# A change to a kernel

A Trainium2 kernel in Tile. Each change is traced through the code before it is run; then its result is given, and at the end why.

## The inputs

From the reference program:

~~~python
kernel_name = 'mk_pixart_seq_d1_seqx_r4_8f379d'
~~~

The reference program's inputs, by name, type and shape:

~~~text
x: float32 [8, 512, 256]
cond_1024: float32 [8, 256]
ctx_1024: float32 [8, 64, 256]
L0_xcond_ln_gamma: float32 [256]
L0_xcond_ln_beta: float32 [256]
L0_xcond_Wq: float32 [256, 256]
L0_xcond_Wk: float32 [256, 256]
L0_xcond_Wv: float32 [256, 256]
L0_xcond_router_W: float32 [768, 3]
L0_xcond_router_b: float32 [3]
L0_xcond_e_w1: float32 [3, 768, 512]
L0_xcond_e_b1: float32 [3, 512]
L0_xcond_e_w2: float32 [3, 512, 256]
L0_xcond_e_b2: float32 [3, 256]
L0_xcond_gate_w1: float32 [768, 256]
L0_xcond_gate_b1: float32 [256]
L0_xcond_gate_w2: float32 [256, 256]
L0_xcond_gate_b2: float32 [256]
L0_xcond_out_w: float32 [256, 256]
L0_xcond_out_b: float32 [256]
~~~

## The kernel

This version passes the check below. Parts that the changes do not touch are left out, as marked.

~~~python
from contextlib import ExitStack
import concourse.bass as bass
import concourse.tile as tile
from concourse import mybir
from concourse.masks import make_identity
from concourse._compat import with_exitstack
F32 = mybir.dt.float32
AF = mybir.ActivationFunctionType
ALU = mybir.AluOpType
AX = mybir.AxisListType
PSUM = bass.MemoryType.PSUM
@with_exitstack
# ... lines 13 to 36 left out
):
    nc = tc.nc
    P = 128
    B, T, H = x.shape
    CT = context.shape[1]
    E, C3, RH = e_w1.shape
    KH = H // P
    NT = T // P
    RC = RH // P
    NE = E * RC
# ... lines 47 to 49 left out
    ED = E - 1
# ... lines 51 to 53 left out
    const = ctx.enter_context(tc.tile_pool(name="const", bufs=1))
    dram = ctx.enter_context(tc.tile_pool(name="dram", bufs=2, space=bass.MemoryType.DRAM))
    setup = ctx.enter_context(tc.tile_pool(name="setup", bufs=2))
    xpool = ctx.enter_context(tc.tile_pool(name="xpool", bufs=2))
    npool = ctx.enter_context(tc.tile_pool(name="npool", bufs=2))
    work = ctx.enter_context(tc.tile_pool(name="work", bufs=2))
    hpool = ctx.enter_context(tc.tile_pool(name="hpool", bufs=1))
    psum = ctx.enter_context(tc.tile_pool(name="psum", bufs=1, space=PSUM))
    spare = []
    bank_of = {}
    def bank(i, name):
        ps = psum.tile([P, 512], F32, tag=f"b{i}", name=name)
        bank_of[ps.name] = i
        return ps
    def spares(*banks):
        spare[:] = banks
    def misc(name):
        spare.append(spare.pop(0))
        return bank(spare[-1], name)
# ... lines 73 to 82 left out
    TB = 32
    NH = T // 2
    NJ = NH // TB
# ... lines 86 to 92 left out
    def load_x(b):
        x_sb[b] = xpool.tile([P, NT, H], F32, tag="x", name=f"x_{b}")
        j, a = b // 2, b % 2
        if j == 0:
            rows = x[b].rearrange("(t p) d -> p t d", p=P)
# ... lines 98 to 102 left out
    def load_x_blocks(b):
        S["xb", b] = xpool.tile([P, KH, T], F32, tag="xb", name=f"xb_{b}")
# ... lines 105 to 109 left out
    NX = B * CT // P
# ... lines 111 to 125 left out
    rows = scr[:, P : 2 * P]
# ... lines 127 to 162 left out
    w1 = const.tile([P, 2 * KH, R0 + ED], F32, tag="w1", name="w1")
# ... lines 164 to 174 left out
        (a11, a12), (a21, a22) = a
# ... lines 176 to 205 left out
    vT = const.tile([P, KH, B * CT], F32, tag="vT", name="vT")
# ... lines 207 to 223 left out
    def wake(n):
        if not ps_wake:
            ps_wake.append(misc("ps_wake"))
# ... lines 227 to 229 left out
    def small_transposes():
        pt = either("pt_rows")
        nc.tensor.transpose(pt[:, :P], rows, ident)
        nc.vector.tensor_copy(cols, pt[:, :NR])
        nc.gpsimd.tensor_copy(b2T[:, :, :E], b2_c.rearrange("p e k -> p k e"))
        nc.vector.tensor_copy(
            condT[:, :, :B], pt[:, NR : NR + KH * B].rearrange("p (b k) -> p k b", k=KH)
        )
    def context_transposes(d):
        pt = either(f"pt_ctx_{d}").rearrange("p (k b t q) -> p k b t q", k=KH, b=B, t=NX // 2)
        for k in range(KH):
            for t in range(NX // 2):
                nc.tensor.transpose(
                    pt[:, k, :, t, :], ctx_sb[:, d * (NX // 2) + t, k : H : KH], ident
                )
        dst = ctxT.rearrange("p k (b h c) -> p (k b) h c", b=B, h=2)[:, :, d, :]
        src = pt.rearrange("p k b t q -> p (k b) (t q)")
        (nc.scalar.copy if d else nc.vector.tensor_copy)(dst, src)
    def transpose_weights(dst, w_sb, name, evacuate, in_order=False):
        pt = either(f"pt_{name}")
        for k in range(KH):
            for i in range(KH):
                nc.tensor.transpose(
                    pt[:, k * H + i * P : k * H + (i + 1) * P], w_sb[:, i, k * P : (k + 1) * P], ident
                )
        if in_order:
            dst = dst.rearrange("p k (q i) -> p k i q", i=KH)
            pt = pt.rearrange("p (k i q) -> p k i q", k=KH, i=KH)
        else:
            dst = dst.rearrange("p k n -> p (k n)")
        evacuate(dst, pt)
    def project(w_sb, src, evacuate, name, ms=range(KH), parts=1):
        def part(t, h):
            return t.rearrange("p (b h c) -> p b h c", b=B, h=parts)[:, :, h, :]
# ... lines 264 to 272 left out
    def keep_v(m, ps):
        nc.scalar.copy(vT[:, m, :], ps)
    def join_keys():
        ps = either("ps_kq").rearrange("p (m n) -> p m n", n=H)
# ... lines 277 to 282 left out
        nc.scalar.copy(wkqT, ps)
    def keep_m(m, ps):
        ps = ps.rearrange("p (b c) -> p b c", c=CT)
        first = m0[:, m * B : (m + 1) * B]
        nc.scalar.copy(first, ps[:, :, 0])
        nc.vector.tensor_tensor(
            mr[:, m, :, 1:], ps[:, :, 1:], first.unsqueeze(2).to_broadcast([P, B, CT - 1]), ALU.subtract
        )
    rbias = const.tile([P, NP, ED], F32, tag="rbias", name="rbias")
    def row_half(i):
        return slice(i * CT, (i + 1) * CT)
    rbd = dram.tile([2, NP, ED], F32, tag="rbd", name="rbd")
    def router_anchor():
        ps = either("ps_rb")
        for k in range(KH):
            nc.tensor.matmul(
                ps[:ED, :B], rwd[:, 2 * KH + k, :], condT[:, k, :B], start=(k == 0), stop=False
            )
        for k in range(KH):
            nc.tensor.matmul(
                ps[:ED, :B], rw2[:, k, :ED], beta_c[:, k : k + 1].to_broadcast([P, B]),
                start=False, stop=(k == KH - 1),
            )
        dst = rrow.rearrange("e (i j) -> e j i", i=2)
        src = ps[:ED, :B].rearrange("e (j i) -> e j i", i=2)
        nc.scalar.activation(dst, src, AF.Identity, bias=rb_c[:, 0:1])
    def store_router_anchor():
        nc.gpsimd.dma_start(rbd.rearrange("i j e -> e (i j)"), rrow)
    def load_router_column():
        nc.gpsimd.dma_start(
            rw_all.rearrange("p d e -> p (d e)"),
            router_W[:H, :].rearrange("d e -> (d e)").partition_broadcast(P),
        )
        nc.gpsimd.dma_start(gamma_all, ln_gamma.partition_broadcast(P))
    def router_column():
        nc.gpsimd.tensor_tensor(gg, rw_all[:, :, ED], rw_all[:, :, 0], ALU.subtract)
        nc.gpsimd.tensor_tensor(gg, gg, gamma_all, ALU.mult)
    def spread_router_bias():
        for i in range(2):
            nc.gpsimd.dma_start(
                rbias[row_half(i), :, :].rearrange("p j e -> p (j e)"),
                rbd[i].rearrange("j e -> (j e)").partition_broadcast(CT),
            )
    def store_router_rows(j):
        S["vrd", j] = dram.tile([2, ED, CT], F32, tag="vrd", name=f"vrd_{j}")
        for i in range(2):
            nc.gpsimd.dma_start(
                S["vrd", j][i].rearrange("e c -> c e"), S["vw", j][row_half(i), R0:]
            )
    def spread_router_rows(j):
        vrd = S.pop(("vrd", j))
        S["vr", j] = work.tile([P, ED, 2, TB], F32, tag="vr", name=f"vr_{j}", bufs=1)
        for i in range(2):
            nc.gpsimd.dma_start(
                S["vr", j][row_half(i), :, :, :].rearrange("p e g c -> p (e g c)"),
                vrd[i].rearrange("e c -> (e c)").partition_broadcast(CT),
            )
    abias = const.tile([P, NCH, B], F32, tag="abias", name="abias")
    ar = {}
    def anchor_rows(g):
        n = RC if g < E else KH
        ps = (either if g == E else misc)(f"ps_ar_{g}")[:, : n * QB]
# ... lines 345 to 353 left out
    def anchor_columns(g):
        n = RC if g < E else KH
        cs = slice(g * RC, g * RC + n)
        nc.vector.tensor_tensor(
            abias[:, cs, :],
            ar[g].rearrange("p (c b) -> p c b", b=QB)[:, :, :B],
            b1_c[:, cs].unsqueeze(2).to_broadcast([P, n, B]),
            ALU.add,
        )
    w2o = const.tile([P, NE, H], F32, tag="w2o", name="w2o")
    w2s = const.tile([P, 3, NE // 2, P], F32, tag="w2s", name="w2s")
# ... lines 365 to 367 left out
    ow_sb = const.tile([P, KH, H], F32, tag="ow_sb", name="ow_sb")
    gw2_sb = const.tile([P, KH, H], F32, tag="gw2_sb", name="gw2_sb")
    gw2s = const.tile([P, 3, P], F32, tag="gw2s", name="gw2s")
    w2 = {}
    def load_blocks(dst, src):
        for k in range(dst.shape[1]):
            for i in range(P // TB):
                lo = k * P + i * TB
                nc.sync.dma_start(
                    dst[i * TB : (i + 1) * TB, k, :].rearrange("r (j c) -> r j c", c=TB),
                    src[:, lo : lo + TB].rearrange("(j r) c -> r j c", r=TB),
                )
    def late_scratch():
        scr = scratch(1, 1, "scr_wa")
        wa[1], wa[2] = by_k(scr[:, :HK], RH), by_k(scr[:, HK:], RH)
        scr = scratch(0, 2, "scr_w2")
        w2[0], w2[1] = by_k(scr[:, :HK], RH), by_k(scr[:, HK:], RH)
        scr = scratch(1, 2, "scr_w2T")
        w2[2], w2["T"] = by_k(scr[:, :HK], RH), by_k(scr[:, HK:], RH)
    def load_second(e):
        load_blocks(w2[e], e_w2[e])
    def transpose_second(e):
        for k in range(KH):
            nc.vector.transpose(w2["T"][:, k, :], w2[e][:, k, :])
    def second_layer(e):
        w2T = w2["T"]
        for i in range(0, RC, 2):
            ps = misc(f"ps_w2o_{e}_{i}")
            for d in range(2):
                for k in range(KH):
                    nc.tensor.matmul(
                        ps[:, d * H : (d + 1) * H], w2T[:, k, (i + d) * P : (i + d + 1) * P], ow_sb[:, k, :],
# ... lines 400 to 402 left out
            nc.scalar.copy(w2o[:, c : c + 2, :].rearrange("p c n -> p (c n)"), ps)
# ... lines 404 to 410 left out
    def second_bias():
        ps = misc("ps_b2o")[:, : KH * QB]
# ... lines 413 to 422 left out
        for i in range(KH):
            nc.vector.tensor_scalar(
                b2o[:, i, 1:], b2o[:, i, 1:], b2o[:, i, 0:1], None, ALU.subtract
            )
        nc.vector.tensor_tensor(b2o[:, :, 0], b2o[:, :, 0], ob_c, ALU.add)
    S = {}
# ... lines 429 to 432 left out
    def statistics(b, t0, t1):
        j, i = b // 2, b % 2
        if b % 2 == 0 and t0 == 0:
            S["mv", j] = work.tile([P, 2, NT, nc.vector.BN_AGGR_DIM], F32, tag="mv", name=f"mv_{j}")
        for t in range(t0, t1):
            st = work.tile([P, nc.vector.BN_STATS_DIM], F32, tag="st", name=f"st_{b}_{t}")
# ... lines 439 to 441 left out
    def deviation(b):
        aggregate()
        j, i = b // 2, b % 2
        S["sd", b] = work.tile([P, NT], F32, tag="sd", name=f"sd_{b}")
        nc.scalar.activation(S["sd", b], S["mv", j][:, i, :, 1], AF.Sqrt, bias=eps_t)
    def normalize(b, t0=0, t1=NT):
        mv = S["mv", b // 2][:, b % 2]
        if t0 == 0:
            S["rstd", b] = work.tile([P, NT], F32, tag="rstd", name=f"rstd_{b}")
# ... lines 451 to 453 left out
        for t in range(t0, t1):
            nc.vector.tensor_scalar(
                xn[:, t, :], x_sb[b][:, t, :], mv[:, t, 0:1], rstd[:, t : t + 1], ALU.subtract, ALU.mult
            )
        S["xn", b] = xn
    def scale_x(dst, k, src, vector):
        if vector:
            nc.vector.tensor_scalar(
                dst, src, gamma_c[:, k : k + 1], beta_c[:, k : k + 1], ALU.mult, ALU.add
            )
        else:
            nc.scalar.activation(
                dst, src, AF.Identity, bias=beta_c[:, k : k + 1], scale=gamma_c[:, k : k + 1]
            )
    def transpose_x(b, banks):
        S["nxT", b] = npool.tile([P, KH, T], F32, tag="nxT", name=f"nxT_{b}")
        for k in range(KH):
            pt = banks[k](f"pt_x_{b}_{k}")
            for t in range(NT):
# ... lines 473 to 476 left out
    def logits(j):
        if ("lg", j) not in S:
            S["lg", j] = work.tile([P, E, NJ], F32, tag="lg", name=f"lg_{j}")
            nc.gpsimd.memset(S["lg", j][:, 0, :], 0.0)
        return S["lg", j]
    def router_part(b, t0=0, t1=NT):
        j, a = b // 2, b % 2
        lg = logits(j)
        junk = work.tile([P, H], F32, tag="pv", name=f"junk_{b}", bufs=1)
        sums = lg[:, 2, a * NT : (a + 1) * NT]
        if j == 0:
            sums = work.tile([P, NT], F32, tag="ls", name=f"ls_{b}")
        for t in range(t0, t1):
# ... lines 490 to 492 left out
        if j == 0:
            for h in range(2):
                for q in range(NT):
                    nc.gpsimd.tensor_copy(
                        lg[side(a, h), 2, q::NT], sums[q * TB : (q + 1) * TB, 2 * h : 2 * h + 2]
                    )
    def store_x(b):
        j, a = b // 2, b % 2
        if a == 0:
            S["xd", j] = dram.tile([2, T, H], F32, tag="xd", name=f"xd_{j}")
        for i, h in SIDES:
            nc.sync.dma_start(tile_rows(S["xd", j][i], a, h), S["xn", b][side(i, h), :, :])
    def regroup_x(b):
        xg = work.tile([P, KH, T], F32, tag="xg", name=f"xg_{b}", bufs=1)
        load_blocks(xg, S["xd", b // 2][b % 2])
        S["xg", b] = xg
    def transpose_blocks(b):
        xg = S.pop(("xg", b))
        nxT = npool.tile([P, KH, T], F32, tag="nxT", name=f"nxT_{b}")
# ... lines 512 to 515 left out
    def combine_x(j, engine, ts=range(4)):
        b11, b21, b12, b22 = (S["nxT", 2 * j + i][:, k, :] for i in range(2) for k in range(KH))
        if 0 in ts:
            S["T", j] = work.tile([P, 3, T], F32, tag="T", name=f"T_{j}", bufs=1)
        t1, t2, t4 = (S["T", j][:, i, :] for i in range(3))
        t3 = b12
        for i, (dst, p, q) in enumerate(((t1, b12, b11), (t2, b22, t1), (t3, b22, b12), (t4, b21, t2))):
            if i in ts:
                engine.tensor_tensor(dst, p, q, ALU.subtract)
    def scores(j):
        ps = misc(f"ps_s_{j}")
# ... lines 527 to 536 left out
        w = work.tile([P, 2, NJ, TB], F32, tag="w", name=f"w_{j}", bufs=1)
# ... lines 538 to 542 left out
        mx = work.tile([P, NJ], F32, tag="mx", name=f"mx_{j}")
        nc.vector.tensor_reduce(mx, tokens, AX.XY, ALU.max)
        sm = work.tile([P, NJ], F32, tag="sm", name=f"sm_{j}")
        S["sm", j] = sm
        if j == 0:
            nc.vector.tensor_tensor(w, w, by_token(mx), ALU.subtract)
            nc.scalar.activation(w, w, AF.Exp, scale=SCALE)
            return
        nmx = work.tile([P, NJ], F32, tag="nmx", name=f"nmx_{j}")
# ... lines 552 to 557 left out
    def sum_weights(j):
        nc.vector.tensor_reduce(
            S["sm", j], S["w", j].rearrange("p g j c -> p j g c"), AX.XY, ALU.add
        )
    def by_token(a):
        return a.unsqueeze(1).unsqueeze(3).to_broadcast([P, 2, NJ, TB])
    def softmax(j):
        w, sm = S["w", j], S.pop(("sm", j))
        rs = work.tile([P, NJ], F32, tag="rs", name=f"rs_{j}")
        nc.vector.reciprocal(rs, sm)
        nc.vector.tensor_tensor(w, w, by_token(rs), ALU.mult)
    def turn_weights(j):
        wT, w = work.tile([P, T], F32, tag="wT", name=f"wT_{j}", bufs=1), S["w", j]
        S["wT", j] = wT
        nc.vector.transpose(wT, w.rearrange("p g j c -> p (g j c)"))
        for i, h in SIDES:
            nc.vector.transpose(
                wT[side(i, 1 - h), h * NH : (h + 1) * NH],
                w[side(i, h), 1 - h, :, :].rearrange("p j c -> p (j c)"),
            )
    def router_logits(j):
        w, lg, vr = S["w", j], S["lg", j], S["vr", j]
        le = work.tile([P, ED, NJ], F32, tag="le", name=f"le_{j}")
        for e in range(ED):
            pv = work.tile([P, 2, NJ, TB], F32, tag="pv", name=f"pv_{j}_{e}", bufs=1)
            nc.vector.tensor_tensor(
                pv, w, vr[:, e, :, :].unsqueeze(2).to_broadcast([P, 2, NJ, TB]), ALU.mult
            )
            nc.vector.tensor_reduce(
                le[:, e, :], pv.rearrange("p g j c -> p j g c"), AX.XY, ALU.add
            )
        nc.vector.tensor_tensor(
            lg[:, 1:, :], lg[:, 1:, :], rbias[:, j, :].unsqueeze(2).to_broadcast([P, ED, NJ]), ALU.add
        )
        nc.vector.tensor_tensor(lg[:, 1:, :], le, lg[:, 1:, :], ALU.add)
        mx = work.tile([P, NJ], F32, tag="rmx", name=f"rmx_{j}")
        nc.vector.tensor_reduce(mx, lg.rearrange("p e j -> p j e"), AX.X, ALU.max)
        nc.vector.tensor_tensor(
            lg, lg, mx.unsqueeze(1).to_broadcast([P, E, NJ]), ALU.subtract
        )
    def router_exp(j):
        S["ex", j] = work.tile([P, E, NJ], F32, tag="ex", name=f"ex_{j}")
# ... lines 600 to 602 left out
    def router(j):
        ex = S.pop(("ex", j))
        sm = work.tile([P, NJ], F32, tag="rsm", name=f"rsm_{j}")
        nc.vector.tensor_reduce(sm, ex.rearrange("p e j -> p j e"), AX.X, ALU.add)
        rs = work.tile([P, NJ], F32, tag="rrs", name=f"rrs_{j}")
        nc.vector.reciprocal(rs, sm)
        nc.vector.tensor_tensor(
            pr[:, : E * NJ].rearrange("p (e j) -> p e j", j=NJ),
            ex, rs.unsqueeze(1).to_broadcast([P, E, NJ]), ALU.mult,
        )
    def spread_probabilities(j):
        n = E * NJ
        prT = work.tile([P, TB], F32, tag="prT", name=f"prT_{j}", bufs=1)
        nc.vector.transpose(prT, pr)
        pd = dram.tile([len(SIDES), E * NH], F32, tag="pd", name=f"pd_{j}")
        for q, (i, h) in enumerate(SIDES):
# ... lines 619 to 621 left out
        S["pb", j] = work.tile([P, 2, 2, E, NH], F32, tag="pb", name=f"pb_{j}", bufs=1)
# ... lines 623 to 627 left out
    def value_weights(j, g, copy=nc.scalar.copy, whole=True):
        if ("vw", j) not in S:
            S["vw", j] = work.tile([P, R0 + ED], F32, tag="vw", name=f"vw_{j}", bufs=1)
        n0, n1 = (g * RH, (g + 1) * RH) if g < E else (G0, R0 + ED)
        vw = S["vw", j][:, n0:n1]
        ps = misc(f"ps_vw_{j}_{g}")[:, : n1 - n0]
        for k in range(KH):
            nc.tensor.matmul(
                ps,
                vT[:, k, j * 2 * CT : (j + 1) * 2 * CT],
                w1[:, KH + k, n0:n1],
                start=(k == 0),
                stop=(k == KH - 1),
            )
# ... lines 642 to 651 stand in the diff
    U, Z, Y = {}, {}, {}
    last_half, finished = {}, {}
    def product(ps, lhsT, rhs, start=False):
        return nc.tensor.matmul(ps, lhsT, rhs, start=start, stop=True, skip_group_check=not start)
    def half_product(ps, lhsT, rhs, half, start=False):
        prior_half, prior = last_half.get(ps.name, (half, None))
        if prior_half == half or start:
            ins = product(ps, lhsT, rhs, start)
        else:
            tag = bank_of[ps.name]
            if tag not in finished:
                finished[tag] = [tc.alloc_semaphore(f"half_{tag}"), 0]
            finished[tag][1] += 1
            prior.then_inc(finished[tag][0])
            group = f"half_{tag}_{finished[tag][1]}"
            tc.add_to_no_dep_group(group, prior.ins)
            tc.no_tile_sem_insts.add(prior.ins.name)
            nc.tensor.wait_ge(*finished[tag])
            ins = product(ps, lhsT, rhs, start)
            tc.declare_fence(ins.ins, group=group)
        last_half[ps.name] = half, ins
    def read_bank(ps):
        last_half.pop(ps.name, None)
    def fresh(j, e):
        for n, y, z in zip(PAIRS[e], (4, 6), Z_BANKS[e]):
            Y[n], Z[n] = bank(y, f"ps_y_{j}_{n}"), bank(z, f"ps_z_{j}_{n}")
    def evidence(j, groups, W=None):
        todo = []
        for n, new in groups:
            c = 2 * GROUPS[n]
            for i, ps in ((0, Y[n] if new else U[n]), (1, Z[n])):
                todo.append((ps, i, c + (i if new else 1 - i), new))
        if W is not None:
            c = 2 * GROUPS[0]
            todo[:0] = [(Y[0], 0, c, False), (Z[0], 1, c, False)]
# ... lines 687 to 693 stand in the diff
        c = 2 * GROUPS[n] + d
        return S["h", i, c // RC][:, c % RC, :]
    def silu(j, n, i, d, src=None):
        c = 2 * GROUPS[n] + d
        h = chunk(n, i, d)
        nc.scalar.activation(
            h, h if src is None else src, AF.Silu, bias=abias[:, c, 2 * j + i : 2 * j + i + 1]
        )
    def add(n, i, d, part):
        h = chunk(n, i, d)
        nc.vector.tensor_tensor(h, h, part, ALU.add)
    def keep_part(n, i, d, part):
        nc.scalar.copy(chunk(n, i, d), part)
    def hidden(j, q, k, i):
        return S["h", i, 2 * q // RC][:, (2 * q + k) % RC, :]
    def nx_operands(j, n, which):
        q = GROUPS[n]
        c = 2 * q
        A, Bx, T_ = S["nxT", 2 * j], S["nxT", 2 * j + 1], S["T", j]
        def a(k, d):
            return w1[:, k, (c + d) * P : (c + d + 1) * P]
        dst, lhsT, rhs = {
            1: (U, a(0, 0), A[:, 0, :]),
            2: (Y, a(1, 0), A[:, 1, :]),
# ... lines 718 to 723 left out
        return dst[n], lhsT, rhs
    def nx_product(j, n, which, start=False):
        product(*nx_operands(j, n, which), start=start)
# ... lines 727 to 735 left out
    def weigh_chunk(j, m, i, d):
        q = GROUPS[m]
        if d is None:
            b12 = hidden(j, q, 0, 1)
            nc.vector.tensor_tensor(b12, b12, hidden(j, q, 0, 0), ALU.subtract)
# ... lines 741 to 743 left out
    def gate_layer(j, steps):
        n = 0
        for i in range(2):
            for k in range(KH):
                S["hg", i, k] = hpool.tile([P, T], F32, tag=f"hg{i}{k}", name=f"hg_{2 * j + i}_{k}")
        U[n], Z[n], Y[n] = (bank(i, f"ps_{u}_{j}_{n}") for i, u in ((0, "u"), (2, "z"), (3, "y")))
# ... lines 750 to 754 left out
        spares(7, 5)
        nx_product(j, n, 5, True)
        keep_part(n, 1, 1, Z[n])
        for step in steps.get("gate first", ()):
# ... lines 759 to 762 left out
        for step in steps.get("gate early", ()):
            step()
        nx_product(j, n, 3)
        for step in steps.get("gate", ()):
            step()
        nx_product(j, n, 7)
        add(n, 1, 1, U[n])
        for step in steps.get("gate end", ()):
# ... lines 771 to 773 left out
        W = bank(1, f"ps_w_{j}")
        fresh(j, 0)
        evidence(j, [(m, True) for m in PAIRS[0]], W=W)
        add(n, 0, 0, Y[n])
        add(n, 1, 0, Z[n])
        add(n, 1, 1, W)
        silu(j, n, 0, 0)
    def finish_groups(j, groups):
        for n in groups:
            silu(j, n, 0, 1, U[n])
            if n:
                add(n, 1, 0, Z[n])
# ... lines 786 to 788 left out
    def expert_layer(j, e, steps):
        a, b = PAIRS[e]
        def run(point):
            for step in steps.get((e, point), ()):
                step()
        if e:
            finish_groups(j, PAIRS[e - 1])
        run("S")
        for i in range(2):
            S["h", i, e] = h_tile(i, e, f"h_{2 * j + i}_{e}")
        U[a] = bank(3, f"ps_u_{j}_{a}")
# ... lines 800 to 803 left out
        U[b] = bank(1, f"ps_u_{j}_{b}")
# ... lines 805 to 811 left out
        if e > 1 or e and j:
            weigh(j, 4)
            run("W")
            weigh(j, 1)
        spares(*Z_BANKS[1 - e % 2])
        nx_product(j, a, 2)
        add(a, 0, 0, Y[a])
        nx_product(j, a, 5)
        keep_part(a, 1, 1, Z[a])
        run("A")
# ... lines 822 to 827 left out
        add(b, 0, 0, Y[b])
# ... lines 829 to 831 left out
        spares(*Z_BANKS[1 - e % 2], 4, 6)
        run("B")
        for n in (a, b):
            nx_product(j, n, 7)
            add(n, 1, 1, U[n])
        for n in (a, b):
            weigh_early(n)
        run("C")
        if e:
            weigh(j, 6 if j or e > 1 else 10)
        for n in (a, b):
            silu(j, n, 1, 1)
            weigh_rest(n)
        for n in (a, b):
            nx_product(j, n, 3)
        run("D")
        for n in (a, b):
            nx_product(j, n, 4)
        if e + 1 < E:
            fresh(j, e + 1)
# ... lines 852 to 857 stand in the diff
        "P1.1 Z.1 | w11.0 s00.0 s11.0",
        "P4.0 Z.2 | st0.0",
        "U.0 P1.1 | st0.1 st0.2",
        "P5.2 Z.0 | k00.1 st0.3",
        "P1.2 P4.0 | k11.2 a10.0",
        "P2.3 P5.1 | st1.0 s10.0 st1.1 s01.0",
        "Y.2 P1.2 | st1.2",
        "P2.1 V.2 | st1.3 k00.2 g0 dev",
        "P6.1 P2.2 | g1",
        "P1.3 P3.2 | a00.2",
        "P6.2 P6.1 | g2 g3",
        "P3.2 P1.3 | k10.1 nm0.0",
        "Y.1 P5.3 | nm0.1 k00.3 nm0.2",
        "P5.1 Z.3 | nm0.3 xd0 s00.2 nm1.0 nm1.1",
        "Y.3 P6.2 | k11.1 nm1.2 nm1.3 xd1 xb0 xg xb1",
        "P7.1 P2.1 | w00.2 k10.2 lg0.0",
        "P5.3 P2.3 | a10.2",
        "P6.3 P7.1 | a00.1 s10.2 a00.3 k11.3",
        "P7.2 V.1 | a11.1 s00.1",
        "P1.4 P6.3 | w10.2 s00.3 w00.1",
        "Y.4 P7.2 | s11.1 w00.3 k10.3",
        "P1.6 P1.4 | a11.2",
        "U.1 P3.3 | w11.1 s11.2 lg0.1 k00.4",
        "P4.1 V.3 | w11.2",
        "U.2 P1.6 | lg0.2 lg0.3",
        "P4.2 P4.1 | lg1.0 k00.6 lg1.1",
        "P6.4 P3.1 | s01.1 lg1.2 lg1.3",
        "P7.3 P4.2 | w01.1",
        "P3.1 P6.4 | df.2 s01.2",
        "P6.6 P7.3 | w01.2 k10.4 a10.1",
        "P3.3 P5.6 | a11.3 s10.1",
        "P1.5 P6.6 | a10.3 s11.3 w10.1",
        "P7.4 Z.6 | s10.3 w11.3 k10.6",
        "P2.4 P1.5 | w10.3",
        "P4.3 P5.5 | df.1 k00.5 df.3",
        "U.3 P2.4 |",
        "P5.6 Z.5 | a00.4",
        "P6.5 P4.3 | s00.4 k11.6 w00.4",
        "P7.6 Z.4 | s01.3",
        "P5.5 P6.5 | w01.3",
        "P2.5 P7.6 | k10.5 k11.5",
        "Y.5 P3.6 | a11.6",
        "Y.6 P7.4 | s11.6 w11.6",
        "P7.5 P5.4 |",
        "P4.6 V.5 |",
        "P5.4 P7.5 |",
        "U.6 P3.5 | k11.4 a11.5",
        "P2.6 V.6 | a11.4 s11.5 s11.4 w11.5",
        "P3.5 P2.5 | w11.4",
        "P4.5 V.4 | a10.5",
        "U.5 P2.6 | a00.5 s10.5 s00.5",
        "U.4 P3.4 | w10.5 a00.6",
        "P4.4 P4.5 | w00.5 s00.6",
        "P3.6 P4.6 | df.5 s01.5 w00.6",
        "P3.4 P4.4 | s01.6 a10.6",
# ... lines 913 to 923 left out
    def half_layers(j):
        W = {}
        banks_of = {"U": U, "V": Z, "Y": Y, "Z": Z, "W": W}
        def target(kind, n):
            role = kind[0] if kind[0] != "P" else nx_role(kind)
            dst = banks_of[role]
            key = f"{'Z' if role == 'V' else role}.{n}"
            fresh_ = (n or role == "W") and (j, key) not in opened
            if fresh_:
                opened.add((j, key))
                dst[n] = bank(HOME[key], f"ps_{key[0].lower()}_{j}_{n}")
            return dst, fresh_
        def nx_role(kind):
            return {"2": "Y", "3": "Z", "5": "Z"}.get(kind[1], "U")
        def half(token, k):
            kind, n = token.split(".")
            n = int(n)
            dst, start = target(kind, n)
            rows = row_half(k)
            if kind[0] == "P":
                ps, lhsT, rhs = nx_operands(j, n, int(kind[1]))
                half_product(ps, lhsT[rows, :], rhs[rows, :], k, start)
# ... lines 946 to 952 stand in the diff
            "vw": lambda: value_differences(j, 1),
            "r": lambda: (router(j), spread_probabilities(j)),
            "xb0": lambda: load_x_blocks(2 * j),
            "xb1": lambda: load_x_blocks(2 * j + 1),
            **{f"g{n}": lambda n=n: gate_differences(j, (n,)) for n in range(4)},
        }
        ahead = {
            "dev": lambda: [deviation(b0 + i) for i in range(2)],
            "xd0": lambda: store_x(b0),
            "xd1": lambda: store_x(b0 + 1),
            "xg": lambda: regroup_x(b0),
        }
        by_tile = {"st": statistics, "nm": normalize, "lg": router_part}
        def step(token):
# ... lines 967 to 969 left out
            if token in ahead or token[:2] in by_tile:
                if j + 1 == NP:
                    return
                if token in ahead:
                    ahead[token]()
                    return
                i, t = int(token[2]), int(token[4])
                by_tile[token[:2]](b0 + i, t, t + 1)
# ... lines 978 to 988 left out
            elif kind == "w11" and not n:
                add(n, 1, 1, W[0])
                read_bank(W[0])
            elif kind[0] == "w":
                weigh_chunk(j, n, i, d)
            elif kind[0] == "a":
                part = {(0, 0): Y, (1, 1): U, (1, 0): Z}[i, d][n]
                add(n, i, d, part)
                read_bank(part)
            elif kind == "s01":
# ... lines 999 to 1006 left out
        for slot in SLOTS:
            products, steps = slot.split("|")
            for k, token in enumerate(products.split()):
                half(token, k)
# ... lines 1011 to 1014 left out
    def gate_differences(j, steps=range(4)):
        (b11, b12), (b21, b22) = [[S["hg", i, k] for i in range(2)] for k in range(2)]
        if 0 in steps:
            gate_sums[j] = [
                work.tile([P, T], F32, tag=tag, name=f"g_{name}_{j}", bufs=n)
                for name, tag, n in (("t2", "r21", 1), ("t3", "yb", 2), ("t4", "yb", 2))
            ]
        t2, t3, t4 = gate_sums[j]
        todo = ((b12, b12, b11), (t2, b22, b12), (t3, t2, b11), (t4, b21, t2))
        for n in steps:
            dst, p, m = todo[n]
            nc.vector.tensor_tensor(dst, p, m, ALU.subtract)
    def outputs(j, steps):
        last = j == NP - 1
        def run(point):
            for step in steps.get(point, ()):
                step()
# ... lines 1032 to 1034 left out
        def scratch_x(tag):
            return work.tile([P, T], F32, tag=tag, name=f"g_{tag}_{j}", bufs=1)
        def gate(k, i, src, part=None):
            if part is not None:
                nc.vector.tensor_tensor(hg[k][i], src, part, ALU.add)
                src = hg[k][i]
            nc.scalar.activation(hg[k][i], src, AF.Sigmoid, bias=gb2_c[:, k : k + 1])
        t2, t3, t4 = gate_sums.pop(j)
        g1, g2, g22 = scratch_x("r11"), scratch_x("r12"), scratch_x("r22")
        u, z, y = (bank(i, f"ps_g{n}_{j}") for n, i in (("u", 0), ("z", 2), ("y", 4)))
        product(u, gw[0][0], b11, start=True)
        product(z, gw2s[:, S1, :], b12, start=True)
# ... lines 1047 to 1050 left out
        nc.scalar.copy(g1, u)
        nc.scalar.copy(g22, z)
        spares(6, 7, 4)
        product(y, gw[0][1], b21, start=True)
        product(u, gw2s[:, S2, :], t2)
        nc.scalar.copy(g2, u)
        finish_silu()
        gate(0, 0, g1, y)
        product(z, gw2s[:, S4, :], b22)
        gate(0, 1, g2, z)
        product(u, gw[1][0], t3)
        gate(1, 1, g22, u)
        run("begin")
        weigh_last()
        run("gate")
        NQ = NE // 2
# ... lines 1067 to 1074 stand in the diff
        def subtract(dst, other):
            (k, i), (k2, i2), (k3, i3) = dst, *other
            for e in range(E):
                d, p, m = (
                    S["h", ii, e].rearrange("p (q k) t -> p q k t", k=2)[:, :, kk, :]
                    for kk, ii in ((k, i), (k2, i2), (k3, i3))
                )
                nc.vector.tensor_tensor(d, p, m, ALU.subtract)
        def bias_sum(role, i, row):
            r = work.tile([P, T], F32, tag=role, name=f"{role}_{j}", bufs=1)
            nc.scalar.activation(
                by_side(r), pb[:, row, :, 1, :], AF.Identity, bias=b2o[:, i, 0:1],
                scale=b2o[:, i, 1:2],
            )
            for e in range(2, E):
                nc.vector.scalar_tensor_tensor(
                    by_side(r), pb[:, row, :, e, :], b2o[:, i, e : e + 1], by_side(r), ALU.mult, ALU.add
                )
            return r
        def keep(r, ps):
            nc.vector.tensor_tensor(r, r, ps, ALU.add)
        def store(yb, i, row, ts, queues):
            rows_out = out[2 * j + row, ts, :].rearrange("(j r) c -> r j c", r=TB)
            for m in range(P // TB):
                lo = i * P + m * TB
                queues[m % len(queues)].dma_start(
                    rows_out[:, :, lo : lo + TB],
                    yb[m * TB : (m + 1) * TB, ts].rearrange("r (j c) -> r j c", c=TB),
                )
        def finish(r, ps, i, row):
            yb = work.tile([P, T], F32, tag="yb", name=f"yb_{2 * j + row}_{i}")
            nc.vector.tensor_tensor(r, r, ps, ALU.add)
            nc.vector.tensor_tensor(r, r, S["hg", row, i], ALU.mult)
            nc.vector.transpose(yb, r)
            nc.gpsimd.tensor_tensor(yb, yb, S["xb", 2 * j + row][:, i, :], ALU.add)
            store(yb, i, row, slice(0, T), (nc.sync,))
        def finish_early(r, i, row):
            xb = S["xb", 2 * j + row][:, i, :]
            yb = work.tile([P, T], F32, tag="yb", name=f"yb_{2 * j + row}_{i}")
            nc.vector.transpose(yb, xb)
            nc.vector.tensor_tensor(r, r, S["hg", row, i], ALU.mult)
            nc.vector.tensor_tensor(r, r, yb, ALU.add)
# ... lines 1117 to 1120 left out
        def finish_late(r, ps, i, row):
            g = gated(ps, i, row, slice(0, T))
            nc.vector.tensor_tensor(r, r, g, ALU.add)
            nc.vector.transpose(g, r)
            store(g, i, row, slice(0, T), (nc.sync,))
        r11, r22, r12, r21 = (
            bias_sum(f"r{i + 1}{row + 1}", i, row) for i, row in ((0, 0), (1, 1), (0, 1), (1, 0))
        )
        ug = u
        u, y, z = (bank(i, f"ps_{n}2_{j}") for i, n in ((1, "u"), (3, "y"), (5, "z")))
        experts(u, lambda q: a(q, 0, 0), 0, 0, start=True)
        product(ug, gw[1][1], t4)
        gate(1, 0, ug)
        keep(r11, u)
        run("P1")
        experts(z, combo(S1), 0, 1, start=True)
        subtract((0, 1), ((1, 1), (0, 1)))
        keep(r22, z)
        subtract((0, 0), ((0, 1), (0, 0)))
        run("P5")
        experts(u, combo(S2), 0, 1)
# ... lines 1142 to 1148 stand in the diff
            experts(u, lambda q: a(q, 1, 0), 0, 0)
            finish(r22, u, 1, 1)
            run("P7")
            experts(z, combo(S4), 1, 1)
            finish(r12, z, 0, 1)
            run("P3")
            experts(u, lambda q: a(q, 1, 1), 0, 1)
            finish(r21, u, 1, 0)
            run("P4")
            return
        def turn_rest(r):
            rest = work.tile([P, 2, NT, P], F32, tag="xg", name="rest", bufs=1)
            for n, part in enumerate((S["hg", 0, 0], r)):
                pt = misc(f"pt_rest_{n}")
                for t in range(NT):
                    ts = slice(t * P, (t + 1) * P)
                    nc.tensor.transpose(pt[:, ts], part[:, ts], ident)
                nc.scalar.copy(rest[:, n, :, :].rearrange("p t c -> p (t c)"), pt)
            return rest
        def token_experts(ps, t):
            for q in range(NQ):
                product(ps, hidden(j, q, 1, 0)[:, t * P : (t + 1) * P], a(q, 0, 1), start=q == 0)
        def finish_rows(y, rest, ps, t, queue):
            nc.vector.tensor_tensor(y, ps, rest[:, 0, t, :], ALU.mult)
            nc.vector.tensor_tensor(y, y, rest[:, 1, t, :], ALU.add)
            queue.dma_start(out[2 * j, t * P : (t + 1) * P, :P], y)
        subtract((0, 1), ((1, 0), (0, 1)))
        experts(z, combo(S4), 1, 1)
        finish_early(r11, 0, 0)
        finish_early(r21, 1, 0)
        finish(r12, z, 0, 1)
        experts(u, lambda q: a(q, 1, 0), 0, 0)
        finish(r22, u, 1, 1)
        rest = turn_rest(r11)
        experts(u, lambda q: a(q, 1, 1), 0, 1)
        tokens = [bank(b, f"ps_tokens_{b}")[:, :P] for b in (2, 0, 5, 3)]
        for t in range(NT):
            token_experts(tokens[t], t)
        finish_late(r21, u, 1, 0)
        y = work.tile([P, NT, P], F32, tag="yb", name="y_rows")
        for t in range(NT):
            finish_rows(y[:, t, :], rest, tokens[t], t, nc.sync if t % 2 else nc.scalar)
    with tc.manual_schedule(engines=None):
# ... lines 1192 to 1196 left out
        for d in range(2):
            half = slice(d * NX // 2, (d + 1) * NX // 2)
            nc.sync.dma_start(ctx_sb[:, half, :], ctx_rows[:, half, :])
        nc.sync.dma_start(wv_sb, pairs_of(Wv))
        load_table(AF.Sqrt)
        load_x(0)
        load_x(1)
# ... lines 1204 to 1210 left out
        transpose_weights(wqT, wq_sb, "wq", nc.scalar.copy, True)
# ... lines 1212 to 1215 left out
        statistics(0, 0, NT)
# ... lines 1217 to 1219 left out
        statistics(1, 0, NT)
# ... lines 1221 to 1226 left out
        transpose_x(0, (misc, misc))
        load_router_column()
        value_weights(0, E)
        transpose_x(1, (misc, either))
# ... lines 1231 to 1236 left out
        combine_x(0, nc.vector, (0, 1))
        scores(0)
        anchor_rows(0)
        combine_x(0, nc.gpsimd, (2,))
        router_column()
        spread_router_bias()
        combine_weights(0)
        spread_router_rows(0)
        sum_weights(0)
        softmax(0)
        turn_weights(0)
        late_scratch()
        load_anchor(1)
        load_anchor(2)
        nc.sync.dma_start(ow_sb, rows_of(out_w))
        nc.sync.dma_start(gw2_sb, rows_of(gate_w2))
        load_second(0)
        for j in range(NP):
            within, between = {}, {}
            def put(where, n, step, *args):
                where.setdefault(n, []).append(lambda: step(*args))
            if j == 0:
                put(within, "gate first", value_weights, 0, 0, nc.scalar.copy, False)
                put(within, "gate early", value_differences, 0, 0)
                put(within, "gate early", value_weights, 0, 1, nc.scalar.copy, False)
                put(within, "gate", load_table, AF.Silu)
                put(within, (0, "S"), combine_x, 0, nc.vector, (3,))
                put(within, (0, "S"), value_differences, 0, 1)
                put(within, (0, "S"), router_part, 0)
                put(within, (0, "A"), router_part, 1)
                put(within, (0, "A"), load_x, 2)
                put(within, (0, "A"), load_x, 3)
                put(within, (0, "B"), combine_weights, 1)
                put(within, (0, "B"), combine_weights, 2)
                put(within, (0, "B"), combine_gate)
                put(within, (0, "A"), router_logits, 0)
                put(within, (0, "A"), load_second, 1)
                put(within, (0, "C"), transpose_second, 0)
                put(within, (0, "C"), value_weights, 0, 2)
                put(within, (0, "C"), anchor_rows, 1)
                put(within, (0, "C"), anchor_columns, 1)
                put(within, (0, "C"), anchor_rows, 2)
                put(within, (0, "C"), second_bias)
                put(within, (0, "C"), router_exp, 0)
                put(within, (0, "D"), router, 0)
                put(within, (0, "C"), load_second, 2)
                put(within, (0, "D"), second_layer, 0)
                put(within, (0, "D"), spread_probabilities, 0)
                put(within, (0, "D"), combine_second, 0)
                put(within, (1, "A"), transpose_second, 1)
                put(within, (1, "B"), second_layer, 1)
                put(within, (1, "B"), combine_second, 1)
                put(within, (1, "C"), transpose_second, 2)
# ... lines 1290 to 1306 stand in the diff
                    for b in (b0, b1):
                        put(within, (1, "S"), deviation, b)
                    for b in (b0, b1):
                        put(within, (1, "S"), normalize, b)
                        put(within, (1, "S"), store_x, b)
                    put(within, (1, "C"), regroup_x, b0)
                    put(within, (1, "B"), router_part, b0)
                    put(within, (1, "B"), router_part, b1)
                put(between, "begin", transpose_blocks, b0)
                put(between, "gate", regroup_x, b1)
                put(between, "begin", value_weights, j + 1, E)
# ... lines 1318 to 1331 stand in the diff
            else:
                for e in range(E):
                    expert_layer(j, e, within)
            outputs(j, between)
_INS = ["x", "cond_1024", "ctx_1024"] + [
    "L0_xcond_" + n
    for n in (
        "ln_gamma", "ln_beta", "Wq", "Wk", "Wv", "router_W", "router_b", "e_w1", "e_b1", "e_w2",
        "e_b2", "gate_w1", "gate_b1", "gate_w2", "gate_b2", "out_w", "out_b",
    )
]
_OUTS = [((8, 512, 256), "float32")]
def kernel(**inputs):
    import numpy as _np
    import concourse.bacc as _bacc
# ... lines 1347 to 1355 left out
    for i, (shape, dtype) in enumerate(_OUTS):
# ... lines 1357 to 1363 left out
~~~

## The check

Each version is built for the chip and then run in the instruction-level simulator with its race detector on. The run must end, and the outputs must be finite and agree with the reference within bounds. A version can fail by a data race, a semaphore race, a deadlock, NaN or inf, wrong values, a read of memory that it has not written, or a refusal by the build. The simulator fills memory that was never written with NaN and refuses most reads of bytes that still belong to an earlier tile. Tile gives a tile its slot at its first write; tiles of one tag take their slots in the order in which the code first writes them, while other ready work may be reordered; a deadlock over slots is found when the kernel is built. The race detector takes semaphore waits and drains, with what follows from them, as order. Queue order serves between TensorE's matmuls and transposes, except in the row-tile case below; on another engine it does not order a compute instruction's write after an earlier compute instruction's read, whatever the distance. It also counts as data races, when nothing orders them, two engines on one PSUM bank and 32-partition quadrant, reads included; two matmuls from different row tiles of one tiling mode into one bank and quadrant; and two Pool instructions in which different Q7 cores both read or both write the same 16 partitions, the cores being counted from each operand's start partition. A wait on an engine's compute instruction covers its earlier compute instructions. Most reads of SBUF or PSUM bytes last written under another tensor's name are refused, padding included.

## Change 1, to the kernel above

~~~diff
--- before.py
+++ after.py
@@ -642,10 +642,143 @@
         copy(vw, ps)
         if whole and g < E:
             value_differences(j, g)
+    def values(j, c=0):
+        return S["vw", j] if j < 2 or c >= NE else w1[:, KH + j - 2, :]
     def value_differences(j, g):
-        odd = S["vw", j][CT:, g * RH : (g + 1) * RH]
+        odd = values(j)[CT:, g * RH : (g + 1) * RH]
         odd = odd.rearrange("p (q i c) -> p q i c", i=2, c=P)
         nc.vector.tensor_tensor(odd[:, :, 0, :], odd[:, :, 0, :], odd[:, :, 1, :], ALU.subtract)
+    V = {}
+    def values_together(e, point):
+        pool_add = lambda dst, a, b: nc.gpsimd.tensor_tensor(dst, a, b, ALU.add)
+        pool_sub = lambda dst, a, b: nc.gpsimd.tensor_tensor(dst, a, b, ALU.subtract)
+        def v(j, k):
+            return vT[:, k, j * P : (j + 1) * P]
+        def w(k, g):
+            return w1[:, KH + k, g * RH : (g + 1) * RH]
+        def out(g):
+            return S["vw", 1][:, g * RH : (g + 1) * RH]
+        def home(tag, *names):
+            t = work.tile([P, T], F32, tag=tag, name=f"v_{names[0]}", bufs=2 if tag == "yb" else 1)
+            n = len(names)
+            for m, name in enumerate(names):
+                V[name] = t[:, m * (T // n) : (m + 1) * (T // n)]
+            return t
+        def chain(c, n):
+            V[c] = bank(n, f"ps_v{c}")
+        def add_product(c, lhsT, rhs, start=False):
+            product(V[c], lhsT, rhs, start=start)
+        def single(c, lhsT, rhs, dst):
+            ps = misc(f"ps_v{c}")
+            product(ps, lhsT, rhs, start=True)
+            nc.scalar.copy(dst, ps)
+        def read(c, dst, sign=1):
+            if sign > 0:
+                nc.scalar.copy(dst, V[c])
+            else:
+                nc.scalar.mul(dst, V[c], -1.0)
+        at = e, point
+        if at == (1, "S"):
+            home("yb", "F1")
+            home("r11", "F3")
+            pairs = home("w", "a9", "a1", "a11", "a7").rearrange("p (n c) -> p n c", c=P)
+            home("yb", "na4", "na2", "a5", "a3")
+            home("r21", "G1")
+            t = xpool.tile([P, KH, T], F32, tag="xb", name="v_t")
+            V["t5"], V["t21"] = t[:, 0, :], t[:, 1, :]
+            t = xpool.tile([P, KH, T], F32, tag="xb", name="v_u")
+            V["t6"], V["t22"] = t[:, 0, :], t[:, 1, :]
+            home("r12", "t1")
+            home("r22", "t31")
+            pool_add(V["F1"], w(1, 0), w(1, 1))
+            pool_add(V["F3"], V["F1"], w(0, 0))
+            every = vT[:, :, P:].rearrange("p k (n c) -> p k n c", c=P)
+            pool_sub(pairs[:, :3, :], every[:, 0, :, :], every[:, 1, :, :])
+            pool_sub(V["na4"], v(2, 1), v(3, 1))
+            pool_sub(V["na2"], V["na4"], v(2, 0))
+            pool_sub(V["a3"], V["a1"], V["a11"])
+            pool_add(V["a11"], V["a9"], V["a11"])
+            pool_add(V["a5"], v(1, 1), v(2, 1))
+            pool_add(V["G1"], w(0, 0), w(1, 0))
+            pool_add(V["a7"], v(1, 1), v(2, 0))
+        elif at == (1, "A"):
+            chain("c1", 5)
+            spares(7)
+            add_product("c1", v(3, 1), w(1, 1), True)
+            read("c1", w(1, 1))
+        elif at == (1, "B"):
+            spares(7, 4, 6)
+            add_product("c1", V["na2"], V["F3"])
+            read("c1", V["t21"])
+            pool_add(V["F3"], V["F3"], w(0, 1))
+        elif at == (1, "C"):
+            add_product("c1", V["a1"], V["F1"])
+            read("c1", V["t1"], -1)
+            single("c6", V["a5"], w(1, 2), V["t6"])
+            t = xpool.tile([P, NT, H], F32, tag="x", name="v_x2").rearrange("p t d -> p (t d)")
+            V["F5"], V["Fb"] = t[:, :T], t[:, T:]
+            t = xpool.tile([P, NT, H], F32, tag="x", name="v_x3").rearrange("p t d -> p (t d)")
+            V["G3"], V["G2"] = t[:, :T], t[:, T:]
+            pool_add(V["G2"], w(1, 0), w(1, 2))
+            pool_add(V["G3"], w(0, 0), w(0, 2))
+        elif at == (1, "D"):
+            single("c5", V["na4"], V["G1"], V["t5"])
+            add_product("c1", V["a3"], w(0, 0))
+            read("c1", w(1, 0), -1)
+            pool_add(V["F5"], V["F3"], w(0, 2))
+            pool_sub(V["t21"], V["t21"], V["t5"])
+            pool_add(w(0, 0), V["t1"], V["t5"])
+            pool_add(V["Fb"], V["G2"], V["G3"])
+            t = home("pv", "na8", "na6", "nv2", "na10").rearrange("p (n c) -> p n c", c=P)
+            ahead = vT[:, 0, 2 * P :].rearrange("p (n c) -> p n c", c=P)
+            nc.scalar.mul(t[:, 2:, :], ahead, -1.0)
+            pool_sub(t[:, :2, :], t[:, 2:, :], v(1, 0).unsqueeze(1).to_broadcast([P, 2, P]))
+            pool_sub(V["na10"], V["na10"], V["a9"])
+        elif at == (2, "C"):
+            chain("c3", 6)
+            add_product("c3", V["nv2"], V["F3"], True)
+            read("c3", V["t31"])
+            pool_sub(V["t21"], V["t21"], V["t31"])
+        elif at == (2, "D"):
+            add_product("c3", V["a7"], V["F5"])
+            read("c3", V["t22"])
+            pool_add(V["F5"], V["F5"], w(1, 2))
+            pool_add(V["t22"], V["t22"], V["t6"])
+        elif at == (2, "E"):
+            t = work.tile([P, 3, T], F32, tag="T", name="v_T", bufs=1)
+            V["t33"], V["t4"], V["G5"] = (t[:, n, :] for n in range(3))
+            add_product("c3", V["na8"], w(0, 2))
+            read("c3", V["t33"])
+            pool_add(V["G5"], V["Fb"], w(0, 1))
+            pool_add(V["G3"], V["G3"], w(0, 1))
+        elif at == (E, "begin"):
+            spares(4)
+            chain("c2", 6)
+            add_product("c2", v(1, 1), V["F5"], True)
+            read("c2", out(2))
+            chain("c4", 7)
+            add_product("c4", v(3, 0), w(0, 1), True)
+            read("c4", V["t4"])
+            pool_sub(w(0, 2), V["t22"], out(2))
+            pool_sub(out(2), out(2), V["t33"])
+            pool_add(w(1, 1), w(1, 1), V["t4"])
+            nc.gpsimd.tensor_copy(w(0, 1), V["t21"])
+        elif at == (E, "P1"):
+            add_product("c2", V["na6"], V["Fb"])
+            read("c2", out(1))
+            add_product("c4", V["na10"], V["G5"])
+            read("c4", V["t4"])
+            pool_sub(out(0), V["t33"], out(1))
+            pool_sub(out(1), out(1), V["t4"])
+        elif at == (E, "P5"):
+            spares(4, 6)
+            add_product("c4", V["a9"], V["G3"])
+            read("c4", V["t33"])
+            pool_add(out(0), out(0), V["t33"])
+        elif at == (E, "P6"):
+            add_product("c4", V["a11"], V["G2"])
+            read("c4", w(1, 2), -1)
+            pool_sub(w(1, 2), w(1, 2), w(1, 0))
     GROUPS = (NE // 2, *range(NE // 2))
     PAIRS = [(1 + 2 * e, 2 + 2 * e) for e in range(E)]
     Z_BANKS = ((5, 7), (0, 2), (5, 7))
@@ -687,7 +820,7 @@
             todo[4:4] = [(U[0], 0, c + 1, False), (W, 1, c + 1, True)]
         for ps, i, c, start in todo:
             half = slice(i * CT, (i + 1) * CT)
-            product(ps, S["vw", j][half, c * P : (c + 1) * P], S["wT", j][half, :], start=start)
+            product(ps, values(j, c)[half, c * P : (c + 1) * P], S["wT", j][half, :], start=start)
     def chunk(n, i, d):
         if n == 0:
             return S["hg", i, d]
@@ -852,6 +985,7 @@
             evidence(j, [(m, False) for m in (a, b)] + [(m, True) for m in PAIRS[e + 1]])
         else:
             evidence(j, [(m, False) for m in (a, b)])
+        run("E")
     SLOTS = (
         "Y.0 W.0 | vw",
         "P2.2 P5.2 | r a00.0",
@@ -946,7 +1080,7 @@
                 return
             c = 2 * GROUPS[n] + (k if kind in ("Y", "Z") and n else 1 - k if n else kind in ("U", "W"))
             half_product(
-                dst[n], S["vw", j][rows, c * P : (c + 1) * P], S["wT", j][rows, :], k, start
+                dst[n], values(j, c)[rows, c * P : (c + 1) * P], S["wT", j][rows, :], k, start
             )
         b0 = 2 * j + 2
         simple = {
@@ -1067,8 +1201,10 @@
         pb = S["pb", j]
         def a(q, i, k):
             return w2o[:, 2 * q + k, i * P : (i + 1) * P]
-        def experts(ps, lhs, k, i, start=False):
+        def experts(ps, lhs, k, i, start=False, point=None):
             for q in range(NQ):
+                if point is not None and q == NQ // 2:
+                    run(point)
                 product(ps, lhs(q), hidden(j, q, k, i), start=start and q == 0)
         def combo(s):
             return lambda q: w2s[:, s, q, :]
@@ -1142,7 +1278,7 @@
         keep(r12, u)
         run("P6")
         if j + 1 < NP:
-            experts(y, lambda q: a(q, 0, 1), 1, 0, start=True)
+            experts(y, lambda q: a(q, 0, 1), 1, 0, start=True, point="P2 half")
             finish(r11, y, 0, 0)
             run("P2")
             subtract((0, 1), ((1, 0), (0, 1)))
@@ -1290,17 +1426,18 @@
                 put(within, (1, "C"), anchor_columns, 2)
                 put(within, (1, "D"), second_layer, 2)
                 put(within, (1, "D"), combine_second, 2)
-            if j:
-                put(within, "gate", value_weights, j, 1, nc.scalar.copy, False)
-            else:
-                put(within, (1, "C"), load_x_blocks, 0)
+            if j == 0:
                 put(within, (2, "A"), gate_differences, 0)
-                put(within, (2, "C"), load_x_blocks, 1)
+                for e, point in ((1, "S"), (1, "A"), (1, "B"), (1, "C"), (1, "D"), (2, "A"), (2, "C"), (2, "D"), (2, "E")):
+                    put(within, (e, point), values_together, e, point)
             if j + 1 < NP:
                 b0, b1 = 2 * j + 2, 2 * j + 3
                 if j + 2 < NP:
-                    put(between, "begin", load_x, b0 + 2)
-                    put(between, "begin", load_x, b1 + 2)
+                    put(between, "begin" if j else "P2", load_x, b0 + 2)
+                    put(between, "begin" if j else "P2", load_x, b1 + 2)
+                if j == 0:
+                    put(between, "P1", load_x_blocks, 0)
+                    put(between, "P1", load_x_blocks, 1)
                 if j == 0:
                     for b in (b0, b1):
                         put(within, (0, "D"), statistics, b, 0, NT)
@@ -1318,14 +1455,21 @@
                 put(between, "begin", store_router_rows, j + 1)
                 put(between, "begin", spread_router_rows, j + 1)
                 put(between, "P5", transpose_blocks, b1)
-                put(between, "P6", value_weights, j + 1, 2)
-                put(between, "P2", scores, j + 1)
-                put(between, "P2", combine_x, j + 1, nc.gpsimd)
+                put(between, "P2 half", scores, j + 1)
+                put(between, "P2 half", combine_x, j + 1, nc.gpsimd)
                 put(between, "P7", softmax, j + 1)
-                put(between, "P7", value_weights, j + 1, 0)
+                put(between, "P7", turn_weights, j + 1)
                 put(between, "P7", router_logits, j + 1)
-                put(between, "P3", turn_weights, j + 1)
+                if j:
+                    put(between, "P5", value_differences, j + 1, 0)
+                    put(between, "P3", value_differences, j + 1, 2)
+                else:
+                    put(between, "P7", value_differences, 1, 0)
+                    put(between, "P3", value_differences, 1, 2)
                 put(between, "P3", router_exp, j + 1)
+            if j == 0:
+                for point in ("begin", "P1", "P5", "P6"):
+                    put(between, point, values_together, E, point)
             gate_layer(j, within)
             if j:
                 half_layers(j)
~~~

### Trace

1. The hunks, in order.
 - Hunk 1 adds `values` (pairs 2 and 3 read expert values from `w1[:, KH + j - 2, :]`) and `values_together`. It borrows tags yb, r11, r12, r21, r22, w, pv, T, xb and x. It opens PSUM chains c1 (bank 5), c3 (6), c2 (6) and c4 (7), and uses spare banks.
 - Hunks 2 and 4 point `evidence` and the half products at `values(j, c)`.
 - Hunk 3 adds point "E" to `expert_layer`.
 - Hunks 5 and 6 add "P2 half" inside `experts`.
 - Hunk 7 puts the nine `values_together` steps, moves `load_x_blocks` to "P1", and moves `load_x` of pair 2 to "P2".
 - Hunk 8 drops `value_weights` for groups 0 and 2, re-places `scores`, `turn_weights` and the differences, and adds the four late steps.

2. Sizes. `Z_BANKS` has three rows, so E=3. `SLOTS` uses groups 0 to 6, so NE=12, RC=4, RH=512. B=8, T=512, CT=64 and NP=4. One product is [128,128] by [128,512], which is one 2 KiB bank.

3. Is the algebra right? Write x_j=v(j,0), y_j=v(j,1), and b0g, b1g for the weights.
 - c1 runs y3·b11, then +(y2−y3−x2)(b00+b10+b11), then +(x2−y2)(b10+b11), then +(x2−y2−x3+y3)b00. The total is −(x3b00+y3b10), and its negative goes to `w(1, 0)`: C30.
 - `w(0, 0)` = t1+t5 = x2b00+y2b10: C20.
 - t21 = y2b11−x2(b00+b10+b11), and subtracting t31 = −x2(b00+b01+b10+b11) gives C21.
 - t22−out(2) gives x2b02+y2b12.
 - out(2)−t33 gives x1b02+y1b12.
 - out(1)−t4 gives x1b01+y1b11.
 - out(0) after P5 gives x1b00+y1b10.
 - P6 gives x3b02+y3b12 once `w(1, 0)` is subtracted.
 - `w(1, 1)` = y3b11+x3b01.
 All nine close, so wrong values do not come from the formulas.

4. Is a weight overwritten before its last use? b11 is overwritten at (1,"A"), after F1 was formed at (1,"S"). b00 is overwritten at (1,"D"), after G3 and the c1 product. b10 is overwritten there too, after G2. b02 and b01 last until "begin", after G5 and the c4 product. The last `value_weights` of pair 0 with w1 is at (0,"C"). This closes.

5. Do borrowed SBUF slots clash?
 - `w`: the last printed read of w_0 is `router_logits(0)` at (0,"A"). The pairs tile is read until P6, and w_1 is first written by `scores(1)` at "P2 half", after `run("P6")`.
 - `T`: T_0 ends with `nx_product(j, n, 4)`, before `run("E")`. T_1 comes at "P2 half", after the P5 use of t33.
 - `x`: x_2 and x_3 end at `router_part` in (1,"B"). The Fb, G2, G3 and F5 tiles end by P6, and `load_x(4)` is now at "P2".
 - `xb`: the tiles of t21, t22, t5 and t6 are last read at "begin", and `load_x_blocks` runs at "P1".
 - `yb` and `r21`: `gate_differences` at (2,"A") follows the last reads at (1,"D").
 - `pv`: `router_part` at (1,"B") precedes the home at (1,"D"), and the next user is `router_logits(1)` at P7.
 - F3 in r11 and t31 in r22 end at (2,"C").
 No sum of space grows, since each tile has its tag's size.

6. Operands. The Pool operations touch only SBUF and start at partition 0 on both sides. PSUM is evacuated by ScalarE alone, which accords with the Trainium skill's PSUM page: GpSimd cannot reach PSUM. These are legal.

7. The PSUM bank c1. At (1,"A"), `chain("c1", 5)` takes a tile of tag b5, and the pool has `bufs=1`. Its accessors run on: `add_product("c1", ...)` and `read("c1", ...)` at (1,"A"), (1,"B"), (1,"C") and (1,"D"). The tile is released only after the last of them. Question: does any step between "A" and "D" ask for bank 5?

8. After "A", `expert_layer` executes `spares(*Z_BANKS[1 - e % 2], 4, 6)` just before `run("B")`. With e=1, `1 - e % 2` is 0, so `spare` = [5, 7, 4, 6]. The `spares(7)` set inside (1,"A") is thereby lost.

9. Order of the steps at (1,"B"). `put(within, (1, "B"), second_layer, 1)` and `combine_second` are appended first. The loop that appends `values_together` comes after them in the source, and `put` only appends. So `second_layer(1)` runs with [5, 7, 4, 6], and the `spares(7, 4, 6)` of `values_together` comes too late for it.

10. `second_layer(1)`: at i=0, `misc("ps_w2o_1_0")` executes `spare.append(spare.pop(0))` and returns `bank(5, ...)`. At i=2 it returns bank 7. The first is a new tile on b5 while c1 has three further products and three further reads to come. The first matmul into ps_w2o_1_0 therefore needs c1 released. That release needs the c1 products of (1,"B"), (1,"C") and (1,"D"), which stand behind that matmul in TensorE's code.

11. Can reordering save it? The later c1 products do not take data from `second_layer(1)`, so a free scheduler could lift them ahead. But the body stands in `tc.manual_schedule(engines=None)`, and the slot tables and hand-placed semaphores are written for code order. With code order kept, the matmul waits for instructions behind itself on its own queue: a cycle over slot b5, found at the build.

12. The other chains. c3 opens on bank 6 at (2,"C") with spares [0, 2, 4, 6], and no printed step there takes `misc` before (2,"E"). c2 (6) and c4 (7) open at "begin" under `spares(4)`. c2 ends at P1, P5 restores (4, 6) after `transpose_blocks`, and c4 ends at P6. The (1,"D") `second_layer(2)` rotates over [7, 4, 6], so bank 5 is safe there. `fresh(j, 2)` takes 5 after c1's last read. Only (1,"B") is uncovered.

13. Moved steps. `S["vw", 1]` is created at "begin" by `value_weights(1, E)` before `out(2)` is written, and vw_0 ends with the evidence of e=2. `value_differences(1, 0)` at P7 follows P5's out(0). For pair 2 the data lies in `w1` from pair 0's outputs on. These close.

14. Forecast: algebra and SBUF lifetimes hold. The fault met first is the request of bank 5 by `second_layer(1)` while c1 still holds it, which should end as a slot deadlock at the build. The one doubt is whether the scheduler may lift the c1 products past it.

Verdict before the run: it deadlocks (chance of passing: 15 in 100).

### Result

The version deadlocked.

~~~text
DeadlockException: Deadlock detected!
Tile ps_w2o_1_0_754 (needed by I-755, InstMatmult from kernel.py::398) is waiting for a slot of tag 'b5' of pool 'psum' (bufs=1); all of that tag's slots are held by ps_vc1_741.
Tile xg_3_1002 (needed by I-1003, InstDMACopy from kernel.py::376) is waiting for a slot of tag 'xg' of pool 'work' (bufs=1); all of that tag's slots are held by xg_2_801.
If the tiles on a line above must be live at the same time, raise bufs= for their tag or give some of them another tag.
  line 1503, in kernel: with _tile.TileContext(nc) as tc:
~~~

## Trying a fix

Steps 8 to 10 found it: `ps_w2o_1_0` is the b5 tile that waits, `ps_vc1` the one that holds the slot. The `xg` line likely follows, its transposes standing behind the stuck matmul. A repair must drop bank 5 from `spare` before `second_layer(1)` runs.

~~~diff
--- before.py
+++ after.py
@@ -1421,4 +1421,5 @@
                 put(within, (0, "D"), combine_second, 0)
                 put(within, (1, "A"), transpose_second, 1)
+                put(within, (1, "B"), spares, 7, 4, 6)
                 put(within, (1, "B"), second_layer, 1)
                 put(within, (1, "B"), combine_second, 1)
~~~

With the list [7, 4, 6], `second_layer(1)` takes banks 7 and 4, so c1 keeps 5 until (1,"D"). Bank 4 is free there, `Y[a]` having been added before. The later `spares(7, 4, 6)` only restarts the rotation, and no tile grows. The risk is a second fault that the deadlock hid: another slot, an unseen request for a bank, or a race in the many reused tiles. The printed lifetimes speak against it. Chance of passing: 77 in 100.

The patched version passed the check.

The run confirms that the b5 cycle was the only fault the check met, and that the `xg` line went with it; the patched version was not run on a chip. The patch cures the fault. It keeps the whole change and gives up only bank 5 in the rotation of `second_layer(1)`. Leaving 5 out of the `spares` call before `run("B")` for pair 0 and e=1 would also serve. The "must" of the try was too strict: the slot rule asks only that `second_layer(1)` take no tile on c1's bank before c1's last read.

## Why change 1 failed

The deciding rule is the slot rule: with one buffer per bank tag, a new tile on a bank waits for the last access to the tile that holds it. Here that last access, the read of c1 at "D", stood behind the waiting matmul in the code.

The clash came from two habits that meet at this point: `expert_layer` resets the spare list and `put` only appends. In the kernel before the change the same `second_layer` line was safe because no long chain held bank 5.

On a chip. The build stops while the instructions are being ordered, so no program exists and nothing reaches a chip.

The trace in hindsight. Steps 8 to 10 decided the case and hold.

Step 14 left open whether the scheduler could lift the c1 products past the matmul; the deadlock settles that it did not. Step 11's account of `tc.manual_schedule(engines=None)` was an inference about the builder. Step 12 spoke only of printed steps. The trace did not foresee the `xg` line, which was no separate fault: the patched version passed without a change to that tag.

To carry over. When a change keeps a PSUM accumulation open across several step points, list every call between them that resets or draws from the spare-bank rotation or asks for a bank by number, in the order in which the steps run, and check that none of them takes the held bank before the last access to the accumulation.
